# A change to a kernel

A Trainium2 kernel in Tile for eight cores. Each change is traced through the code before it is run; then its result is given, and at the end why.

## The inputs

From the reference program:

~~~python
kernel_name = 'mk_adaln_d1_jaxref_r4_8ba7d6'
~~~

The reference program's inputs, by name, type and shape, before any split over the cores:

~~~text
L0_attn_x: bfloat16 [1, 4096, 256]
L0_attn_Wq: bfloat16 [256, 256]
L0_attn_Wk: bfloat16 [256, 256]
L0_attn_Wv: bfloat16 [256, 256]
L0_attn_Wo: bfloat16 [256, 256]
L0_ffn_ln_scale: bfloat16 [256]
L0_ffn_ln_bias: bfloat16 [256]
L0_ffn_attn_w: bfloat16 [256, 256]
L0_ffn_attn_b: bfloat16 [256]
L0_ffn_gate_w: bfloat16 [8, 256]
L0_ffn_w1: bfloat16 [8, 256, 1024]
L0_ffn_b1: bfloat16 [8, 1024]
L0_ffn_w2: bfloat16 [8, 1024, 256]
L0_ffn_b2: bfloat16 [8, 256]
L0_ffn_next_w: bfloat16 [256, 256]
L0_ffn_next_b: bfloat16 [256]
L0_c: bfloat16 [1, 256]
L0_wmod: bfloat16 [256, 1536]
~~~

## The kernel

This version passes the check below. Parts that the changes do not touch are left out, as marked.

~~~python
import numpy as np
import ml_dtypes
import concourse.bass as bass
from concourse import mybir
FP32 = mybir.dt.float32
BF16 = mybir.dt.bfloat16
ALU = mybir.AluOpType
ACT = mybir.ActivationFunctionType
ENG = mybir.EngineType
AX = mybir.AxisListType
SHIFT = 48.0
DEN_MAX, DEN_MIN = 1e35, 1e-31
SCALE = 0.25
S, D, H, HD = 4096, 256, 16, 16
def input_shard_spec():
    return {}
def _consts():
    bf = ml_dtypes.bfloat16
    inv = 1.0 / 10000.0 ** (np.arange(0, HD, 2, dtype=np.float64) / HD)
    ang = np.arange(S, dtype=np.float64)[:, None] * inv[None, :]
    cos = np.repeat(np.cos(ang), 2, axis=1).T
    sin = np.repeat(np.sin(ang), 2, axis=1).T
    ktab = np.tile(np.concatenate([cos, sin], 0), (4, 1)).astype(np.float32)
    qtab = np.zeros((8, 128, 2, 512), np.float32)
    for i in range(8):
        qtab[i, :, 0] = np.tile(cos[:, i::8], (8, 1))
        qtab[i, :, 1] = np.tile(sin[:, i::8], (8, 1))
# ... lines 28 to 66 left out
    units, cur, room = [], [], 512
    for kt, lo, hi in segs:
# ... lines 69 to 79 left out
UNITS_A = _pack([(kt, 16 * kt, 512) for kt in range(32)])
UNITS_B = _pack(
    [(kt, 16 * kt, 384) for kt in range(24)] + [(kt, max(384, 16 * kt), 512) for kt in range(32)]
)
def kernel(tc, ins, outs):
# ... lines 85 to 88 left out
    ktab_d = nc.inline_tensor(ktab, name="ktab_c")
# ... lines 90 to 96 left out
    pid = nc.sync.partition_id()
# ... lines 98 to 105 left out
    ):
        early_cm = tc.sbuf_pool(name="early", bufs=1)
        ep = early_cm.__enter__()
        def psm(dt=FP32):
            return ps_m.tile([128, 512 if dt == FP32 else 1024], dt, name="m", tag="m")
        perm_t = cp.tile([128, 896], BF16, name="perm_t")
        ident = perm_t[:, 768:896]
        cT = cp.tile([128, 2], BF16, name="cT")
        wk_n = ep.tile([128, 2, 256], BF16, name="wk_n", tag="wkn")
        wq_n = ep.tile([128, 2, 256], BF16, name="wq_n", tag="wqn")
        wv_n = ep.tile([128, 2, 256], BF16, name="wv_n", tag="wvn")
        wmod = ep.tile([128, 2, 1536], BF16, name="wmod")
        x_own = cp.tile([128, 4, 256], BF16, name="x_own")
        xc = [None] * 8
        ct = [None] * 8
        qt_t = ep.tile([128, 2, 512], FP32, name="qt_t")
        mA_t = cp.tile([128, 128], BF16, name="mA_t")
        mI_t = cp.tile([128, 18], BF16, name="mI_t")
        ei_t = cp.tile([128, 2, 128], BF16, name="ei_t")
        idf = cp.tile([128, 128], FP32, name="idf")
        w1 = cp.tile([128, 8, 2, 1024], BF16, name="w1")
        b1p = cp.tile([128, 1024], BF16, name="b1p")
        b2p = cp.tile([128, 256], BF16, name="b2p")
        nbp = cp.tile([128, 256], BF16, name="nbp")
        one0 = cp.tile([128, 128], BF16, name="one0")
        lnsc = cp.tile([128, 2], BF16, name="lnsc")
        lnbi = cp.tile([128, 2], BF16, name="lnbi")
        attb = cp.tile([128, 2], BF16, name="attb")
        def ldw(t, name, eng):
            eng.dma_start(out=t[:], in_=ins[name].rearrange("(k p) d -> p k d", p=128))
        def ldx(c, eng=nc.sync):
            xc[c] = ep.tile([128, 4, 256], BF16, name=f"x{c}", tag="x", bufs=3)
            eng.dma_start(out=xc[c][:], in_=x[512 * c : 512 * c + 512, :].rearrange("(t p) d -> p t d", p=128))
        def ldct(c):
            ct[c] = ep.tile([128, 512], FP32, name=f"ct{c}", tag="ct", bufs=2)
            nc.sync.dma_start(out=ct[c][:], in_=ktab_d[:, 512 * c : 512 * c + 512])
        wm = ins["L0_wmod"].rearrange("(k p) d -> p k d", p=128)
        nc.sync.dma_start(
            out=x_own[:],
            in_=x.rearrange("(t p i) d -> i p t d", i=8, p=128)[bass.ds(pid, 1)].rearrange("i p t d -> p (i t) d"),
        )
        ldx(0, nc.scalar)
        ldw(wk_n, "L0_attn_Wk", nc.scalar)
        nc.sync.dma_start(out=perm_t[:], in_=perm_d[:, :])
        ldw(wq_n, "L0_attn_Wq", nc.scalar)
        nc.scalar.dma_start(out=cT[:], in_=ins["L0_c"][0, :].rearrange("(k p) -> p k", p=128))
        nc.scalar.dma_start(out=wmod[:, :, 0:512], in_=wm[:, :, 0:512])
        ldct(0)
        nc.sync.dma_start(out=qt_t[:], in_=qtab_d[bass.ds(pid, 1)].rearrange("i p a n -> p (i a) n"))
        ldw(wv_n, "L0_attn_Wv", nc.sync)
        nc.sync.dma_start(out=mA_t[:], in_=mA_d[bass.ds(pid, 1)].rearrange("i p n -> p (i n)"))
        nc.sync.dma_start(out=mI_t[:], in_=mI_d[:, :])
        ldx(1)
        ldct(1)
        ldx(2)
        def late_loads():
            nc.sync.dma_start(out=wmod[:, :, 512:1536], in_=wm[:, :, 512:1536])
            nc.sync.dma_start(out=idf[:], in_=idf_d[:, :])
            nc.sync.dma_start(out=ei_t[:], in_=ei_d[:, :, :])
            nc.sync.dma_start(out=b1p[0:8, :], in_=ins["L0_ffn_b1"][:, :])
            nc.sync.dma_start(out=b2p[0:8, :], in_=ins["L0_ffn_b2"][:, :])
            nc.sync.dma_start(out=nbp[0:1, :], in_=ins["L0_ffn_next_b"].rearrange("(o d) -> o d", o=1))
            for t, n in ((lnsc, "L0_ffn_ln_scale"), (lnbi, "L0_ffn_ln_bias"), (attb, "L0_ffn_attn_b")):
                nc.sync.dma_start(out=t[:], in_=ins[n].rearrange("(k p) -> p k", p=128))
        def load_w1():
            for e in range(8):
                nc.sync.dma_start(out=w1[:, e], in_=ins["L0_ffn_w1"][e].rearrange("(k p) h -> p k h", p=128))
        nhalf = cp.tile([128, 8], FP32, name="nhalf")
        nc.gpsimd.memset(nhalf[:], -0.5)
        onec = cp.tile([128, 1], BF16, name="onec")
        nc.gpsimd.memset(onec[:], 1.0)
        zer = cp.tile([128, 128], BF16, name="zer")
        nc.gpsimd.memset(zer[:], 0.0)
        c32 = cp.tile([128, 2], FP32, name="c32")
        ex = cp.tile([128, 2], FP32, name="ex")
        sc = cp.tile([128, 2], BF16, name="sc")
        nc.gpsimd.tensor_copy(out=c32[:], in_=cT[:])
        nc.scalar.activation(out=ex[:], in_=c32[:], func=ACT.Exp, scale=-1.0)
        par = cp.tile([128, 2], FP32, name="par")
        nc.gpsimd.tensor_copy(out=par[:], in_=mI_t[:, 16:18])
        modc = cp.tile([128, 4], FP32, name="modc")
        def silu():
            nc.vector.tensor_scalar(out=ex[:], in0=ex[:], scalar1=1.0, scalar2=None, op0=ALU.add)
            nc.vector.reciprocal(out=ex[:], in_=ex[:])
            nc.vector.tensor_mul(sc[:], c32[:], ex[:])
        def mod_cols():
            mps = psm()
            for m in range(4):
                for k in range(2):
                    nc.tensor.matmul(
                        mps[:, m : m + 1], lhsT=wmod[:, k, 128 * m : 128 * m + 128], rhs=sc[:, k : k + 1],
                        start=(k == 0), stop=(k == 1),
                    )
            nc.scalar.copy(out=modc[:, 0:2], in_=mps[:, 0:2])
            nc.scalar.activation(out=modc[:, 2:4], in_=mps[:, 2:4], func=ACT.Identity, bias=1.0)
        WK = ep.tile([128, 2, 512], BF16, name="WK")
        WQA = ep.tile([128, 2, 512], BF16, name="WQA")
        WQB = ep.tile([128, 2, 512], BF16, name="WQB")
        WV = ep.tile([128, 2, 256], BF16, name="WV")
        def wprep(dst, src, po, n, banks):
            for dk in range(2):
                for hf in range(2):
                    nc.tensor.matmul(
                        banks[dk][:, hf * n : hf * n + n], lhsT=src[:, hf, 128 * dk : 128 * dk + 128],
                        rhs=perm_t[:, po : po + n], start=True, stop=True,
                    )
            for dk in range(2):
                nc.scalar.copy(out=dst[:, dk, :], in_=banks[dk][:, 0 : 2 * n])
        def sbanks():
            sp = ps_s.tile([128, 2, 512], FP32, name="sp", tag="sp")
            return [sp[:, 0, :], sp[:, 1, :]]
        def rstd(mv, nt, name, pool):
            ve = pool.tile([128, nt], FP32, name="ve_" + name, tag=f"ve{nt}")
            rs = pool.tile([128, nt], FP32, name="rs_" + name, tag=f"rs{nt}")
            nc.vector.tensor_scalar(out=ve[:], in0=mv[:, :, 1], scalar1=1e-5, scalar2=None, op0=ALU.add)
            nc.gpsimd.tensor_tensor(out=rs[:], in0=ve[:], in1=nhalf[:, 0:nt], op=ALU.pow)
            return rs
        Z = {}
        def normed(src, name, key):
            st = wp.tile([128, 4, 6], FP32, name="st_" + name, tag="st4")
            mv = wp.tile([128, 4, 2], FP32, name="mv_" + name, tag="mv4")
            for t in range(2):
                nc.vector.bn_stats(out=st[:, t, :], in_=src[:, t, :])
            yield
            for t in range(2, 4):
                nc.vector.bn_stats(out=st[:, t, :], in_=src[:, t, :])
            for t in range(4):
                nc.vector.bn_aggr(out=mv[:, t, :], in_=st[:, t, :])
            rs = rstd(mv, 4, name, wp)
            yield
            z = ep.tile([128, 4, 256], BF16, name="z_" + name, tag="z4", bufs=3)
            Z[key] = z
            for t in range(4):
                nc.vector.tensor_scalar(
                    out=z[:, t, :], in0=src[:, t, :], scalar1=mv[:, t, 0:1], scalar2=rs[:, t : t + 1],
                    op0=ALU.subtract, op1=ALU.mult,
                )
                if t % 2:
                    yield
        def step(g):
            if g is not None:
                next(g, None)
        hT = [ep.tile([128, 2, 512], BF16, name=f"hT{c}", tag=f"hT{c}") for c in range(8)]
        hTo = ep.tile([128, 2, 512], BF16, name="hTo")
        def transp(z, dst, act=False):
            ps = psm(BF16)
            for dk in range(2):
                for t in range(4):
                    nc.tensor.transpose(
                        ps[:, dk * 512 + t * 128 : dk * 512 + t * 128 + 128], z[:, t, 128 * dk : 128 * dk + 128], ident
                    )
            for dk in range(2):
                if act:
                    nc.scalar.activation(
                        out=dst[:, dk, :], in_=ps[:, dk * 512 : dk * 512 + 512], func=ACT.Identity,
                        scale=modc[:, 2 + dk : 3 + dk], bias=modc[:, dk : dk + 1],
                    )
                else:
                    nc.vector.tensor_scalar(
                        out=dst[:, dk, :], in0=ps[:, dk * 512 : dk * 512 + 512],
                        scalar1=modc[:, 2 + dk : 3 + dk], scalar2=modc[:, dk : dk + 1], op0=ALU.mult, op1=ALU.add,
                    )
        KT = [[cp.tile([128, 512], BF16, name=f"KT{G}_{c}", tag=f"KT{G}_{c}") for c in range(8)] for G in range(4)]
        QT = [cp.tile([128, 2, 512], BF16, name=f"QT{G}", tag=f"QT{G}") for G in range(4)]
        VA = [cp.tile([128, 4, 16, 17], BF16, name=f"VA{c}", tag=f"VA{c}") for c in range(8)]
        def kproj(G, c):
            ps = psm()
            for dk in range(2):
                nc.tensor.matmul(
                    ps[:], lhsT=WK[:, dk, 128 * G : 128 * G + 128], rhs=hT[c][:, dk, :], start=(dk == 0), stop=(dk == 1)
                )
            nc.vector.tensor_tensor(out=KT[G][c][:], in0=ps[:], in1=ct[c][:], op=ALU.mult)
        def vproj(c, half):
            ps = psm()
            for tt in range(2):
                t = half * 2 + tt
                for dk in range(2):
                    nc.tensor.matmul(
                        ps[:, tt * 256 : tt * 256 + 256], lhsT=hT[c][:, dk, 128 * t : 128 * t + 128], rhs=WV[:, dk, :],
                        start=(dk == 0), stop=(dk == 1),
                    )
            nc.vector.tensor_copy(
                out=VA[c][:, 2 * half : 2 * half + 2, :, 0:16],
                in_=ps[:].rearrange("p (t h d) -> p t h d", t=2, h=16),
            )
        def qproj(G):
            pa, pb = psm(), psm()
            for w, ps in ((WQA, pa), (WQB, pb)):
                for dk in range(2):
                    nc.tensor.matmul(
                        ps[:], lhsT=w[:, dk, 128 * G : 128 * G + 128], rhs=hTo[:, dk, :], start=(dk == 0), stop=(dk == 1)
                    )
            ta = ep.tile([128, 512], FP32, name="ta", tag="ta")
            tb = ep.tile([128, 512], FP32, name="tb", tag="tb")
            nc.vector.tensor_tensor(out=ta[:], in0=pa[:], in1=qt_t[:, 0, :], op=ALU.mult)
            nc.vector.tensor_tensor(out=tb[:], in0=pb[:], in1=qt_t[:, 1, :], op=ALU.mult)
            tq = ep.tile([128, 512], BF16, name="tq", tag="tq")
            nc.vector.tensor_tensor(out=tq[:], in0=ta[:], in1=tb[:], op=ALU.add)
            for k in range(2):
                nc.vector.tensor_scalar(
                    out=QT[G][:, k, :], in0=tq[:], scalar1=par[:, k : k + 1], scalar2=None, op0=ALU.mult
                )
        nc.gpsimd.memset(VA[0][:, :, :, 16:17], 1.0)
        n0, no = normed(xc[0], "x0", 0), normed(x_own, "own", "own")
        wprep(WQA, wq_n, 256, 256, sbanks())
        ob0 = [ps_o.tile([128, 512], FP32, name=f"wt{k}", tag=f"ot{k}") for k in range(2)]
        wprep(WQB, wq_n, 512, 256, ob0)
        step(no)
        step(no)
        step(n0)
        silu()
        step(no)
        step(no)
        step(n0)
        mod_cols()
        transp(Z["own"], hTo, act=True)
        wprep(WK, wk_n, 0, 256, sbanks())
        step(n0)
        step(n0)
        transp(Z[0], hT[0])
        qproj(0)
        kproj(0, 0)
        wprep(WV, wv_n, 768, 128, sbanks())
        kproj(1, 0)
        qproj(1)
        n1 = normed(xc[1], "x1", 1)
        step(n1)
        step(n1)
        for t in (b1p, b2p, nbp, one0):
            nc.gpsimd.memset(t[:], 0.0)
        nc.gpsimd.memset(one0[0:1, :], 1.0)
        for c in range(1, 8):
            nc.gpsimd.memset(VA[c][:, :, :, 16:17], 1.0)
        late_loads()
        GA = cp.tile([128, 256], FP32, name="GA")
        SB = cp.tile([128, 256], FP32, name="SB")
        CB1 = cp.tile([128, 256], FP32, name="CB1")
        GB = cp.tile([128, 256], FP32, name="GB")
        WOP = cp.tile([128, 2, 256], BF16, name="WOP")
        WA = cp.tile([128, 2, 256], BF16, name="WA")
        WN = cp.tile([128, 2, 256], BF16, name="WN")
        def bg_mod():
            scb = ep.tile([128, 2, 128], BF16, name="scb")
            nc.vector.tensor_copy(out=scb[:], in_=sc[:].unsqueeze(2).to_broadcast([128, 2, 128]))
            tmp = ep.tile([128, 2, 256], FP32, name="gtmp")
            for i, (d0, d1) in enumerate(((GA, SB), (CB1, GB))):
                ps = psm()
                for k in range(2):
                    nc.tensor.matmul(
                        ps[:], lhsT=scb[:, k, :], rhs=wmod[:, k, 512 + 512 * i : 1024 + 512 * i],
                        start=(k == 0), stop=(k == 1),
                    )
                for j, d in enumerate((d0, d1)):
                    src = ps[:, 256 * j : 256 * j + 256]
                    if d is SB:
                        nc.vector.tensor_copy(out=d[:], in_=src)
                    elif d is CB1:
                        nc.vector.tensor_scalar(out=d[:], in0=src, scalar1=1.0, scalar2=None, op0=ALU.add)
                    else:
                        nc.vector.tensor_scalar(
                            out=tmp[:, 0, :], in0=src, scalar1=0.0, scalar2=2.0, op0=ALU.is_ge, op1=ALU.mult
                        )
                        nc.vector.tensor_scalar(
                            out=tmp[:, 1, :], in0=src, scalar1=-1.0, scalar2=None, op0=ALU.mult
                        )
                        nc.vector.tensor_tensor(out=tmp[:, 1, :], in0=tmp[:, 1, :], in1=src, op=ALU.max)
                        nc.vector.tensor_scalar(
                            out=tmp[:, 1, :], in0=tmp[:, 1, :], scalar1=0.25, scalar2=None, op0=ALU.max
                        )
                        nc.vector.scalar_tensor_tensor(
                            out=d[:], in0=tmp[:, 0, :], scalar=-1.0, in1=tmp[:, 1, :], op0=ALU.add, op1=ALU.mult
                        )
                yield
        def bg_wt(dst, src, gain):
            ps = psm(BF16)
            for k in range(2):
                for hf in range(2):
                    nc.tensor.transpose(
                        ps[:, k * 256 + hf * 128 : k * 256 + hf * 128 + 128], src[:, hf, 128 * k : 128 * k + 128], ident
                    )
            for k in range(2):
                if gain is None:
                    nc.vector.tensor_copy(out=dst[:, k, :], in_=ps[:, 256 * k : 256 * k + 256])
                else:
                    nc.vector.tensor_tensor(out=dst[:, k, :], in0=ps[:, 256 * k : 256 * k + 256], in1=gain[:], op=ALU.mult)
            yield
        attb32 = cp.tile([128, 2], FP32, name="attb32")
        lnsc32 = cp.tile([128, 2], FP32, name="lnsc32")
        avg = cp.tile([128, 128], BF16, name="avg")
        nc.gpsimd.tensor_copy(out=lnsc32[:], in_=lnsc[:])
        nc.gpsimd.tensor_copy(out=attb32[:], in_=attb[:])
        nc.gpsimd.memset(avg[:], 1.0 / 256)
        def bg_wa(src):
            ps = psm(BF16)
            for k in range(2):
                for hf in range(2):
                    nc.tensor.transpose(
                        ps[:, k * 256 + hf * 128 : k * 256 + hf * 128 + 128], src[:, hf, 128 * k : 128 * k + 128], ident
                    )
            wt = ep.tile([128, 2, 256], BF16, name="wa_t")
            nc.vector.tensor_copy(out=wt[:].rearrange("p k n -> p (k n)"), in_=ps[:, 0:512])
            ws = ep.tile([128, 2, 256], BF16, name="wa_s")
            for k in range(2):
                nc.vector.tensor_scalar(
                    out=ws[:, k, :], in0=wt[:, k, :], scalar1=lnsc32[:, k : k + 1], scalar2=None, op0=ALU.mult
                )
            yield
            pm = psm()
            for k in range(2):
                nc.tensor.matmul(pm[:, 0:256], lhsT=avg[:], rhs=ws[:, k, :], start=(k == 0), stop=(k == 1))
            for m in range(2):
                for k in range(2):
                    nc.tensor.matmul(
                        pm[:, 256 + m : 257 + m], lhsT=wt[:, k, 128 * m : 128 * m + 128], rhs=lnbi[:, k : k + 1],
                        start=(k == 0), stop=(k == 1),
                    )
            for k in range(2):
                nc.vector.tensor_tensor(out=WA[:, k, :], in0=ws[:, k, :], in1=pm[:, 0:256], op=ALU.subtract)
            nc.vector.tensor_tensor(out=attb32[:], in0=attb32[:], in1=pm[:, 256:258], op=ALU.add)
            yield
        def bg_chunk(c, nx):
            transp(Z[c], hT[c])
            step(nx)
            yield
            kproj(0, c)
            step(nx)
            yield
            vproj(c, 0)
            step(nx)
            yield
            vproj(c, 1)
            step(nx)
            yield
            kproj(1, c)
            yield
        def bg_all():
            vproj(0, 0)
            step(n1)
            yield
            vproj(0, 1)
            step(n1)
            yield
            for c in range(1, 8):
                if c + 2 < 8:
                    ldx(c + 2)
                if c + 1 < 8:
                    ldct(c + 1)
                nx = normed(xc[c + 1], f"x{c + 1}", c + 1) if c + 1 < 8 else None
                yield from bg_chunk(c, nx)
            ldct(0)
            load_w1()
            for G in (2, 3):
                qproj(G)
                yield
                kproj(G, 0)
                yield
        def bg_b():
            wo_n = ep.tile([128, 2, 256], BF16, name="wo_n", tag="wkn")
            wa_n = ep.tile([128, 2, 256], BF16, name="wa_n", tag="wqn")
            wn_n = ep.tile([128, 2, 256], BF16, name="wn_n", tag="wvn")
            ldw(wo_n, "L0_attn_Wo", nc.sync)
            ldw(wa_n, "L0_ffn_attn_w", nc.sync)
            ldw(wn_n, "L0_ffn_next_w", nc.sync)
            for c in range(1, 8):
                if c == 1:
                    ldct(1)
                if c < 7:
                    ldct(c + 1)
                for G in (2, 3):
                    kproj(G, c)
                    yield 1
                if c == 1:
                    for _ in bg_mod():
                        yield 1
                if c == 2:
                    for _ in bg_wt(WOP, wo_n, GA):
                        yield 1
                    for _ in bg_wa(wa_n):
                        yield 1
            for _ in bg_wt(WN, wn_n, None):
                yield 1
            early_cm.__exit__(None, None, None)
            late_cm = tc.sbuf_pool(name="late", bufs=1, reuse_waits="tile")
            lp = late_cm.__enter__()
            late.append(late_cm)
            late.append(lp)
            w2 = lp.tile([128, 8, 8, 256], BF16, name="w2")
            late.append(w2)
            for e in range(8):
                nc.sync.dma_start(out=w2[:, e], in_=ins["L0_ffn_w2"][e].rearrange("(k p) d -> p k d", p=128))
            ready.append(1)
        late = []
        ready = []
        OD = [cp.tile([128, 512], FP32, name=f"OD{G}", tag=f"OD{G}") for G in range(4)]
        bgq = []
        clock = [0]
        def add_bg(g):
            bgq.append([0, g])
        def bg():
            for ent in bgq:
                if ent[0] <= clock[0]:
                    try:
                        d = next(ent[1])
                        ent[0] = clock[0] + (d or 0)
                        return True
                    except StopIteration:
                        bgq.remove(ent)
                        return bg()
            return False
        def scores(unit, G, pr):
            sp = ps_s.tile([128, 2, 512], FP32, name="sp", tag="sp")
            off = 0
            offs = []
            for kt, lo, hi in unit:
                n = hi - lo
                c, kk = kt // 4, kt % 4
                diag = lo == 16 * kt
                for hh in range(2):
                    r = slice(64 * hh, 64 * hh + 64)
                    nc.tensor.matmul(
                        sp[:, hh, off : off + n], lhsT=KT[G][c][r, 128 * kk : 128 * kk + 128], rhs=QT[G][r, pr, lo:hi],
                        start=True, stop=not diag, skip_group_check=True,
                    )
                if diag:
                    for hh in range(2):
                        r = slice(64 * hh, 64 * hh + 64)
                        nc.tensor.matmul(
                            sp[:, hh, off : off + 16], lhsT=mA_t[r, :], rhs=mI_t[r, 0:16],
                            start=False, stop=True, skip_group_check=True,
                        )
                offs.append((kt, off, lo, hi))
                off += n
            pt = pp.tile([128, 2, 512], BF16, name="pt", tag="pt")
            nc.scalar.activation(out=pt[:, :, 0:off], in_=sp[:, :, 0:off], func=ACT.Exp, scale=SCALE, bias=-SHIFT)
            return (G, pr, offs, pt)
        def pv(ot, item):
            for n_i in range(len(item[0][2])):
                for G, pr, offs, pt in item:
                    kt, off, lo, hi = offs[n_i]
                    c, kk = kt // 4, kt % 4
                    for hh in range(2):
                        g = pr + 2 * hh
                        nc.tensor.matmul(
                            ot[G][32 * g : 32 * g + 17, lo:hi], lhsT=VA[c][:, kk, 4 * G + g, :],
                            rhs=pt[:, hh, off : off + hi - lo], start=False, stop=(kt == 31), skip_group_check=True,
                        )
        OT = {}
        pend = []
        def flush(hook):
            it = pend.pop(0)
            G = it[0][0]
            if G not in OT:
                OT[G] = ps_o.tile([128, 512], FP32, name=f"ot{G}", tag=f"ot{G % 2}")
                nc.tensor.matmul(
                    OT[G][:], lhsT=zer[:], rhs=KT[0][0][:], start=True, stop=False, skip_group_check=True
                )
            pv(OT, it)
            for kt, off, lo, hi in it[0][2]:
                if kt % 8 == 7 and lo // 128 == kt // 8:
                    t = kt // 8
                    nc.vector.tensor_copy(out=OD[G][:, 128 * t : 128 * t + 128], in_=OT[G][:, 128 * t : 128 * t + 128])
                    hook(G, t)
        def run_pass(units, groups, rate, hook, acc=0.0, slow=None):
            for unit in units:
                for G in groups:
                    clock[0] += 1
                    a = scores(unit, G, 0)
                    if len(pend) >= 2:
                        flush(hook)
                    acc += rate / 2
                    if acc >= 1:
                        acc -= 1
                        if slow is None or next(slow, 0) == 0:
                            bg()
                    elif slow is not None:
                        bg()
                    b = scores(unit, G, 1)
                    acc += rate / 2
                    if acc >= 1:
                        acc -= 1
                        if slow is None or next(slow, 0) == 0:
                            bg()
                    elif slow is not None:
                        bg()
                    pend.append([a, b])
        add_bg(bg_all())
        run_pass(UNITS_A, (0, 1), 1.25, lambda G, t: None, acc=-0.5)
        X2 = [cp.tile([128, 256], FP32, name=f"X2_{t}", tag=f"X2_{t}") for t in range(4)]
        XA = [cp.tile([128, 2, 128], BF16, name=f"XA_{t}", tag=f"XA_{t}") for t in range(4)]
        lim = cp.tile([128, 8], FP32, name="lim")
        def post(t, fast=False):
# ... lines 597 to 600 left out
            rec = wp.tile([128, 16], FP32, name="rec")
# ... lines 602 to 605 left out
            on = wp.tile([128, 16, 16], BF16, name="on")
# ... lines 607 to 613 left out
        def post_rest(t, on, fast):
# ... lines 615 to 618 left out
            onT = wp.tile([128, 256], BF16, name="onT")
# ... lines 620 to 627 left out
            st = wp.tile([128, 6], FP32, name="st1", tag="st1")
            mv = wp.tile([128, 1, 2], FP32, name="mv1", tag="mv1")
# ... lines 630 to 632 left out
            y = wp.tile([128, 256], FP32, name="y")
# ... lines 634 to 637 left out
            flb = wp.tile([128, 256], BF16, name="flb")
# ... lines 639 to 644 left out
            st2 = wp.tile([128, 6], FP32, name="st2", tag="st1")
            mv2 = wp.tile([128, 1, 2], FP32, name="mv2", tag="mv1")
# ... lines 647 to 649 left out
            flT = wp.tile([128, 256], BF16, name="flT")
# ... lines 651 to 660 left out
            xa = wp.tile([128, 256], BF16, name="xa")
# ... lines 662 to 681 left out
        HP = [None] * 4
# ... lines 683 to 697 left out
        def pre_ffn(t):
            yield from post(t)
            while not ready:
                yield 1
            HP[t] = late[1].tile([128, 2, 512], FP32, name=f"HP{t}", tag=f"HP{t}")
            for mh in range(2):
                ps = psm()
                ffn1_mm(t, mh, ps)
                nc.vector.tensor_copy(out=HP[t][:, mh, :], in_=ps[:])
                yield 1
        def hook(G, t):
            if G == 3:
                g = pre_ffn(t) if t < 2 else post(t, fast=(t == 3))
                if t < 3:
                    add_bg(g)
                posts.append(g)
        slow = bg_b()
        run_pass(UNITS_B, (2, 3), 0.85, hook, slow=slow)
        for _ in slow:
            pass
        while pend:
            flush(hook)
        late_cm, lp, w2 = late
        obA = lp.tile([128, 528], BF16, name="obA")
        ob = [obA[:, 256 * t : 256 * t + 256] for t in range(2)]
        ob += [lp.tile([128, 256], BF16, name=f"ob{t}", tag=f"ob{t}")[:] for t in (2, 3)]
        evA = lp.tile([128, 8, 528], BF16, name="evA")
        slot = [0]
        def pst(dt=FP32):
            slot[0] += 1
            n = 512 if dt == FP32 else 1024
            if slot[0] % 2:
                return psm(dt)
            k = (slot[0] // 2) % 2
            return ps_o.tile([128, n], dt, name="ox", tag=f"ot{k}")
        def ffn(t, lp=lp, w2=w2, ob=ob, act=False):
            hg = lp.tile([128, 8, 128], BF16, name="hg", tag="hg", bufs=3)
# ... lines 735 to 738 left out
            else:
                src = ps_s.tile([128, 2, 512], FP32, name="sp", tag="sp")
# ... lines 741 to 754 left out
            eo = wp.tile([128, 256], BF16, name="eo")
# ... lines 756 to 761 left out
            eoT = wp.tile([128, 256], BF16, name="eoT")
# ... lines 763 to 770 left out
            ge = wp.tile([128, 256], FP32, name="ge")
# ... lines 772 to 774 left out
            yield
        def gather(*moves):
            with tc.collective(
                replica_groups=[list(range(8))], shared_outs=[m[0] for m in moves], sems=len(moves)
            ) as cc:
# ... lines 780 to 783 left out
                for sem, inc, (dst, _, _) in zip(cc.sems, incs, moves):
                    cc.wait_inc(sem, inc, acquire=[dst])
            for _, _, rows in moves:
                for t, e in rows:
# ... lines 788 to 790 left out
        def drain(n):
            while bgq and n:
                clock[0] += 4
                bg()
                n -= 1
        def unsafe_columns():
            u = wp.tile([128, 8], FP32, name="unsafe")
            nc.gpsimd.tensor_scalar(out=u[:, 0:4], in0=lim[:, 0:4], scalar1=DEN_MAX, scalar2=None, op0=ALU.is_gt)
            nc.gpsimd.tensor_scalar(out=u[:, 4:8], in0=lim[:, 4:8], scalar1=DEN_MIN, scalar2=None, op0=ALU.is_lt)
            nc.gpsimd.tensor_copy(out=obA[:, 512:520], in_=u[:])
            nc.gpsimd.tensor_copy(out=obA[:, 520:528], in_=u[:])
        def unsafe_sum():
            ub = wp.tile([128, 1], BF16, name="ub")
            ui = wp.tile([1, 1], mybir.dt.int32, name="ui")
            nc.vector.tensor_reduce(out=ub[:], in_=evA[:, :, 512:528], axis=AX.XY, op=ALU.max)
            pu = psm()
            nc.tensor.matmul(pu[0:1, 0:1], lhsT=ub[:], rhs=onec[:], start=True, stop=True)
            nc.vector.tensor_scalar(out=ui[:], in0=pu[0:1, 0:1], scalar1=1.0, scalar2=None, op0=ALU.min)
            return ui
# ... lines 810 to 830 left out
        ev2 = lp.tile([128, 8, 256], BF16, name="ev2", tag="ev2")
        ev3 = lp.tile([128, 8, 256], BF16, name="ev3", tag="ev3")
# ... lines 833 to 845 left out
        with tc.If(unsafe > 0), tc.sbuf_pool(name="exact", bufs=1) as xp:
            w2x = xp.tile([128, 8, 8, 256], BF16, name="w2x")
            for e in range(8):
                nc.sync.dma_start(out=w2x[:, e], in_=ins["L0_ffn_w2"][e].rearrange("(k p) d -> p k d", p=128))
            mB_t = xp.tile([128, 2, 512], BF16, name="mB_t")
# ... lines 851 to 853 left out
            def exact_heads(t):
                onx = xp.tile([128, 16, 16], BF16, name="onx", tag="onx", bufs=2)
                for h in range(16):
                    G, g = divmod(h, 4)
                    r = slice(64 * (g // 2), 64 * (g // 2) + 64)
                    lq = QT[G][r, g % 2, 128 * t : 128 * t + 128]
                    mx = xp.tile([128, 4], FP32, name="mx", tag="mx", bufs=2)
                    nm = xp.tile([128, 1], FP32, name="nm", tag="nm", bufs=2)
                    def masked(j):
                        sp = ps_s.tile([128, 2, 512], FP32, name="sp", tag="sp")
                        for k in range(2):
                            nc.tensor.matmul(
                                sp[:, k, :], lhsT=lq, rhs=KT[G][2 * j + k][r, :], start=True, stop=True,
                                skip_group_check=True,
                            )
                        if j < t:
                            return sp
                        sm = xp.tile([128, 2, 512], FP32, name="sm", tag="sm", bufs=2)
                        nc.vector.tensor_tensor(out=sm[:], in0=sp[:], in1=mB_t[:], op=ALU.add)
                        return sm
                    for j in range(t + 1):
                        nc.vector.tensor_reduce(out=mx[:, j : j + 1], in_=masked(j)[:], axis=AX.XY, op=ALU.max)
                    nc.vector.tensor_reduce(out=nm[:], in_=mx[:, 0 : t + 1], axis=AX.X, op=ALU.max)
                    nc.vector.tensor_scalar(out=nm[:], in0=nm[:], scalar1=-SCALE, scalar2=None, op0=ALU.mult)
                    po = ps_o.tile([128, 512], FP32, name="pox", tag=f"ot{h % 2}")
                    for j in range(t + 1):
                        pe = pp.tile([128, 2, 512], BF16, name="pt", tag="pt")
# ... lines 881 to 887 left out
                        pT = pp.tile([128, 2, 512], BF16, name="pt", tag="pt")
                        nc.vector.tensor_copy(out=pT[:].rearrange("p a n -> p (a n)"), in_=pst_[:])
                        for m in range(8):
                            nc.tensor.matmul(
                                po[:, 0:17], lhsT=pT[:, m // 4, 128 * (m % 4) : 128 * (m % 4) + 128],
                                rhs=VA[2 * j + m // 4][:, m % 4, h, :], start=(j == 0 and m == 0),
                                stop=(j == t and m == 7),
                            )
                    rx = xp.tile([128, 1], FP32, name="rx", tag="rx", bufs=2)
                    nc.vector.reciprocal(out=rx[:], in_=po[:, 16:17])
                    nc.vector.tensor_scalar(
                        out=onx[:, h, :], in0=po[:, 0:16], scalar1=rx[:, 0:1], scalar2=None, op0=ALU.mult
                    )
                return onx
            for t in range(4):
                HP[t] = None
                for _ in post_rest(t, exact_heads(t), False):
                    pass
                obx = xp.tile([128, 256], BF16, name="obx", tag="obx", bufs=2)
                evx = xp.tile([128, 8, 256], BF16, name="evx", tag="evx", bufs=2)
# ... lines 908 to 911 left out
~~~

## The check

Each version is built for the chip and then run in the instruction-level simulator with its race detector on. The run must end, and the outputs must be finite and agree with the reference within bounds. A version can fail by a data race, a semaphore race, a deadlock, NaN or inf, wrong values, a read of memory that it has not written, or a refusal by the build. The simulator fills memory that was never written with NaN and refuses most reads of bytes that still belong to an earlier tile. Tile gives a tile its slot at its first write; tiles of one tag take their slots in the order in which the code first writes them, while other ready work may be reordered; a deadlock over slots is found when the kernel is built. The race detector takes semaphore waits and drains, with what follows from them, as order. Queue order serves between TensorE's matmuls and transposes, except in the row-tile case below; on another engine it does not order a compute instruction's write after an earlier compute instruction's read, whatever the distance. It also counts as data races, when nothing orders them, two engines on one PSUM bank and 32-partition quadrant, reads included; two matmuls from different row tiles of one tiling mode into one bank and quadrant; and two Pool instructions in which different Q7 cores both read or both write the same 16 partitions, the cores being counted from each operand's start partition. A wait on an engine's compute instruction covers its earlier compute instructions. Most reads of SBUF or PSUM bytes last written under another tensor's name are refused, padding included.

## Change 1, to the kernel above

~~~diff
--- before.py
+++ after.py
@@ -116,8 +116,8 @@
         wv_n = ep.tile([128, 2, 256], BF16, name="wv_n", tag="wvn")
         wmod = ep.tile([128, 2, 1536], BF16, name="wmod")
         x_own = cp.tile([128, 4, 256], BF16, name="x_own")
-        xc = [None] * 8
-        ct = [None] * 8
+        xc = {}
+        ct = {}
         qt_t = ep.tile([128, 2, 512], FP32, name="qt_t")
         mA_t = cp.tile([128, 128], BF16, name="mA_t")
         mI_t = cp.tile([128, 18], BF16, name="mI_t")
@@ -134,11 +134,13 @@
         def ldw(t, name, eng):
             eng.dma_start(out=t[:], in_=ins[name].rearrange("(k p) d -> p k d", p=128))
         def ldx(c, eng=nc.sync):
-            xc[c] = ep.tile([128, 4, 256], BF16, name=f"x{c}", tag="x", bufs=3)
-            eng.dma_start(out=xc[c][:], in_=x[512 * c : 512 * c + 512, :].rearrange("(t p) d -> p t d", p=128))
+            xc[c] = ep.tile([128, 4, 256], BF16, name=f"x{c}")
+            rows = x[512 * c : 512 * c + 512, :] if c != "k" else x.rearrange("(c r) d -> c r d", c=8)[bass.ds(pid, 1)].rearrange("c r d -> (c r) d")
+            eng.dma_start(out=xc[c][:], in_=rows.rearrange("(t p) d -> p t d", p=128))
         def ldct(c):
-            ct[c] = ep.tile([128, 512], FP32, name=f"ct{c}", tag="ct", bufs=2)
-            nc.sync.dma_start(out=ct[c][:], in_=ktab_d[:, 512 * c : 512 * c + 512])
+            ct[c] = ep.tile([128, 512], FP32, name=f"ct{c}")
+            cols = ktab_d[:, 512 * c : 512 * c + 512] if c != "k" else ktab_d[:, bass.ds(pid * 512, 512)]
+            nc.sync.dma_start(out=ct[c][:], in_=cols)
         wm = ins["L0_wmod"].rearrange("(k p) d -> p k d", p=128)
         nc.sync.dma_start(
             out=x_own[:],
@@ -155,9 +157,10 @@
         ldw(wv_n, "L0_attn_Wv", nc.sync)
         nc.sync.dma_start(out=mA_t[:], in_=mA_d[bass.ds(pid, 1)].rearrange("i p n -> p (i n)"))
         nc.sync.dma_start(out=mI_t[:], in_=mI_d[:, :])
+        ldx("k")
+        ldct("k")
         ldx(1)
         ldct(1)
-        ldx(2)
         def late_loads():
             nc.sync.dma_start(out=wmod[:, :, 512:1536], in_=wm[:, :, 512:1536])
             nc.sync.dma_start(out=idf[:], in_=idf_d[:, :])
@@ -245,7 +248,7 @@
         def step(g):
             if g is not None:
                 next(g, None)
-        hT = [ep.tile([128, 2, 512], BF16, name=f"hT{c}", tag=f"hT{c}") for c in range(8)]
+        hT = {c: ep.tile([128, 2, 512], BF16, name=f"hT{c}") for c in (0, 1, "k")}
         hTo = ep.tile([128, 2, 512], BF16, name="hTo")
         def transp(z, dst, act=False):
             ps = psm(BF16)
@@ -265,16 +268,24 @@
                         out=dst[:, dk, :], in0=ps[:, dk * 512 : dk * 512 + 512],
                         scalar1=modc[:, 2 + dk : 3 + dk], scalar2=modc[:, dk : dk + 1], op0=ALU.mult, op1=ALU.add,
                     )
-        KT = [[cp.tile([128, 512], BF16, name=f"KT{G}_{c}", tag=f"KT{G}_{c}") for c in range(8)] for G in range(4)]
+        KG = [cp.tile([128, 8, 512], BF16, name=f"KG{G}") for G in range(4)]
+        VG = cp.tile([128, 8, 4, 16, 17], BF16, name="VG")
+        KL = {(G, c): ep.tile([128, 512], BF16, name=f"KL{G}_{c}") for G in range(2) for c in range(2)}
+        KS = [ep.tile([128, 512], BF16, name=f"KS{G}") for G in range(4)]
+        VL = {c: ep.tile([128, 4, 16, 17], BF16, name=f"VL{c}") for c in (0, 1, "k")}
         QT = [cp.tile([128, 2, 512], BF16, name=f"QT{G}", tag=f"QT{G}") for G in range(4)]
-        VA = [cp.tile([128, 4, 16, 17], BF16, name=f"VA{c}", tag=f"VA{c}") for c in range(8)]
+        def keys(G, c):
+            return KL[G, c][:] if (G, c) in KL else KG[G][:, c, :]
+        def values(G, c):
+            return VL[c][:] if (G, c) in KL else VG[:, c]
         def kproj(G, c):
             ps = psm()
             for dk in range(2):
                 nc.tensor.matmul(
                     ps[:], lhsT=WK[:, dk, 128 * G : 128 * G + 128], rhs=hT[c][:, dk, :], start=(dk == 0), stop=(dk == 1)
                 )
-            nc.vector.tensor_tensor(out=KT[G][c][:], in0=ps[:], in1=ct[c][:], op=ALU.mult)
+            dst = KS[G] if c == "k" else KL[G, c]
+            nc.vector.tensor_tensor(out=dst[:], in0=ps[:], in1=ct[c][:], op=ALU.mult)
         def vproj(c, half):
             ps = psm()
             for tt in range(2):
@@ -285,7 +296,7 @@
                         start=(dk == 0), stop=(dk == 1),
                     )
             nc.vector.tensor_copy(
-                out=VA[c][:, 2 * half : 2 * half + 2, :, 0:16],
+                out=VL[c][:, 2 * half : 2 * half + 2, :, 0:16],
                 in_=ps[:].rearrange("p (t h d) -> p t h d", t=2, h=16),
             )
         def qproj(G):
@@ -305,7 +316,8 @@
                 nc.vector.tensor_scalar(
                     out=QT[G][:, k, :], in0=tq[:], scalar1=par[:, k : k + 1], scalar2=None, op0=ALU.mult
                 )
-        nc.gpsimd.memset(VA[0][:, :, :, 16:17], 1.0)
+        for c in (0, "k", 1):
+            nc.gpsimd.memset(VL[c][:, :, :, 16:17], 1.0)
         n0, no = normed(xc[0], "x0", 0), normed(x_own, "own", "own")
         wprep(WQA, wq_n, 256, 256, sbanks())
         ob0 = [ps_o.tile([128, 512], FP32, name=f"wt{k}", tag=f"ot{k}") for k in range(2)]
@@ -328,14 +340,12 @@
         wprep(WV, wv_n, 768, 128, sbanks())
         kproj(1, 0)
         qproj(1)
-        n1 = normed(xc[1], "x1", 1)
-        step(n1)
-        step(n1)
+        nk, n1 = normed(xc["k"], "xk", "k"), normed(xc[1], "x1", 1)
+        step(nk)
+        step(nk)
         for t in (b1p, b2p, nbp, one0):
             nc.gpsimd.memset(t[:], 0.0)
         nc.gpsimd.memset(one0[0:1, :], 1.0)
-        for c in range(1, 8):
-            nc.gpsimd.memset(VA[c][:, :, :, 16:17], 1.0)
         late_loads()
         GA = cp.tile([128, 256], FP32, name="GA")
         SB = cp.tile([128, 256], FP32, name="SB")
@@ -347,7 +357,7 @@
         def bg_mod():
             scb = ep.tile([128, 2, 128], BF16, name="scb")
             nc.vector.tensor_copy(out=scb[:], in_=sc[:].unsqueeze(2).to_broadcast([128, 2, 128]))
-            tmp = ep.tile([128, 2, 256], FP32, name="gtmp")
+            tmp = ep.tile([128, 2, 256], FP32, name="gtmp", tag="tb")
             for i, (d0, d1) in enumerate(((GA, SB), (CB1, GB))):
                 ps = psm()
                 for k in range(2):
@@ -402,9 +412,9 @@
                     nc.tensor.transpose(
                         ps[:, k * 256 + hf * 128 : k * 256 + hf * 128 + 128], src[:, hf, 128 * k : 128 * k + 128], ident
                     )
-            wt = ep.tile([128, 2, 256], BF16, name="wa_t")
+            wt = ep.tile([128, 2, 256], BF16, name="wa_t", tag="tq")
             nc.vector.tensor_copy(out=wt[:].rearrange("p k n -> p (k n)"), in_=ps[:, 0:512])
-            ws = ep.tile([128, 2, 256], BF16, name="wa_s")
+            ws = ep.tile([128, 2, 256], BF16, name="wa_s", tag="ta")
             for k in range(2):
                 nc.vector.tensor_scalar(
                     out=ws[:, k, :], in0=wt[:, k, :], scalar1=lnsc32[:, k : k + 1], scalar2=None, op0=ALU.mult
@@ -423,67 +433,74 @@
                 nc.vector.tensor_tensor(out=WA[:, k, :], in0=ws[:, k, :], in1=pm[:, 0:256], op=ALU.subtract)
             nc.vector.tensor_tensor(out=attb32[:], in0=attb32[:], in1=pm[:, 256:258], op=ALU.add)
             yield
-        def bg_chunk(c, nx):
-            transp(Z[c], hT[c])
-            step(nx)
-            yield
-            kproj(0, c)
-            step(nx)
-            yield
-            vproj(c, 0)
-            step(nx)
-            yield
-            vproj(c, 1)
-            step(nx)
-            yield
-            kproj(1, c)
-            yield
+        def share(*moves):
+            with tc.collective(
+                replica_groups=[list(range(8))], shared_outs=[m[0] for m in moves], sems=len(moves)
+            ) as cc:
+                incs = [
+                    cc.remote_dma_broadcast_einops(dst, src, remote_sem=sem, repeat="R p f -> S p R f")
+                    for sem, (dst, src) in zip(cc.sems, moves)
+                ]
+                for sem, inc, (dst, _) in zip(cc.sems, incs, moves):
+                    cc.wait_inc(sem, inc, acquire=[dst])
+        shared = []
         def bg_all():
             vproj(0, 0)
+            step(nk)
+            yield
+            vproj(0, 1)
+            step(nk)
+            yield
+            transp(Z["k"], hT["k"])
             step(n1)
             yield
-            vproj(0, 1)
+            kproj(0, "k")
             step(n1)
             yield
-            for c in range(1, 8):
-                if c + 2 < 8:
-                    ldx(c + 2)
-                if c + 1 < 8:
-                    ldct(c + 1)
-                nx = normed(xc[c + 1], f"x{c + 1}", c + 1) if c + 1 < 8 else None
-                yield from bg_chunk(c, nx)
-            ldct(0)
+            kproj(1, "k")
+            step(n1)
+            yield
+            vproj("k", 0)
+            step(n1)
+            yield
+            vproj("k", 1)
+            share(
+                (KG[0][:], KS[0][:]),
+                (VG[:].rearrange("p c t h d -> p c (t h d)"), VL["k"][:].rearrange("p t h d -> p (t h d)")),
+                (KG[1][:], KS[1][:]),
+            )
+            shared.append(1)
+            yield
+            transp(Z[1], hT[1])
+            yield
+            kproj(0, 1)
+            yield
+            vproj(1, 0)
+            yield
+            vproj(1, 1)
+            yield
+            kproj(1, 1)
+            yield
+            kproj(2, "k")
+            yield
+            kproj(3, "k")
+            share((KG[2][:], KS[2][:]), (KG[3][:], KS[3][:]))
             load_w1()
-            for G in (2, 3):
-                qproj(G)
-                yield
-                kproj(G, 0)
-                yield
-        def bg_b():
             wo_n = ep.tile([128, 2, 256], BF16, name="wo_n", tag="wkn")
             wa_n = ep.tile([128, 2, 256], BF16, name="wa_n", tag="wqn")
             wn_n = ep.tile([128, 2, 256], BF16, name="wn_n", tag="wvn")
             ldw(wo_n, "L0_attn_Wo", nc.sync)
             ldw(wa_n, "L0_ffn_attn_w", nc.sync)
             ldw(wn_n, "L0_ffn_next_w", nc.sync)
-            for c in range(1, 8):
-                if c == 1:
-                    ldct(1)
-                if c < 7:
-                    ldct(c + 1)
-                for G in (2, 3):
-                    kproj(G, c)
-                    yield 1
-                if c == 1:
-                    for _ in bg_mod():
-                        yield 1
-                if c == 2:
-                    for _ in bg_wt(WOP, wo_n, GA):
-                        yield 1
-                    for _ in bg_wa(wa_n):
-                        yield 1
-            for _ in bg_wt(WN, wn_n, None):
-                yield 1
+            yield
+            for G in (2, 3):
+                qproj(G)
+                yield
+            yield from bg_mod()
+            yield from bg_wt(WOP, wo_n, GA)
+            yield from bg_wa(wa_n)
+            yield from bg_wt(WN, wn_n, None)
+        def to_late():
             early_cm.__exit__(None, None, None)
             late_cm = tc.sbuf_pool(name="late", bufs=1, reuse_waits="tile")
             lp = late_cm.__enter__()
@@ -523,7 +540,7 @@
                 for hh in range(2):
                     r = slice(64 * hh, 64 * hh + 64)
                     nc.tensor.matmul(
-                        sp[:, hh, off : off + n], lhsT=KT[G][c][r, 128 * kk : 128 * kk + 128], rhs=QT[G][r, pr, lo:hi],
+                        sp[:, hh, off : off + n], lhsT=keys(G, c)[r, 128 * kk : 128 * kk + 128], rhs=QT[G][r, pr, lo:hi],
                         start=True, stop=not diag, skip_group_check=True,
                     )
                 if diag:
@@ -546,7 +563,7 @@
                     for hh in range(2):
                         g = pr + 2 * hh
                         nc.tensor.matmul(
-                            ot[G][32 * g : 32 * g + 17, lo:hi], lhsT=VA[c][:, kk, 4 * G + g, :],
+                            ot[G][32 * g : 32 * g + 17, lo:hi], lhsT=values(G, c)[:, kk, 4 * G + g, :],
                             rhs=pt[:, hh, off : off + hi - lo], start=False, stop=(kt == 31), skip_group_check=True,
                         )
         OT = {}
@@ -557,7 +574,7 @@
             if G not in OT:
                 OT[G] = ps_o.tile([128, 512], FP32, name=f"ot{G}", tag=f"ot{G % 2}")
                 nc.tensor.matmul(
-                    OT[G][:], lhsT=zer[:], rhs=KT[0][0][:], start=True, stop=False, skip_group_check=True
+                    OT[G][:], lhsT=zer[:], rhs=QT[0][:, 0, :], start=True, stop=False, skip_group_check=True
                 )
             pv(OT, it)
             for kt, off, lo, hi in it[0][2]:
@@ -565,8 +582,10 @@
                     t = kt // 8
                     nc.vector.tensor_copy(out=OD[G][:, 128 * t : 128 * t + 128], in_=OT[G][:, 128 * t : 128 * t + 128])
                     hook(G, t)
-        def run_pass(units, groups, rate, hook, acc=0.0, slow=None):
+        def run_pass(units, groups, rate, hook, acc=0.0):
             for unit in units:
+                while unit[-1][0] >= 8 and not shared:
+                    bg()
                 for G in groups:
                     clock[0] += 1
                     a = scores(unit, G, 0)
@@ -575,21 +594,15 @@
                     acc += rate / 2
                     if acc >= 1:
                         acc -= 1
-                        if slow is None or next(slow, 0) == 0:
-                            bg()
-                    elif slow is not None:
                         bg()
                     b = scores(unit, G, 1)
                     acc += rate / 2
                     if acc >= 1:
                         acc -= 1
-                        if slow is None or next(slow, 0) == 0:
-                            bg()
-                    elif slow is not None:
                         bg()
                     pend.append([a, b])
         add_bg(bg_all())
-        run_pass(UNITS_A, (0, 1), 1.25, lambda G, t: None, acc=-0.5)
+        run_pass(UNITS_A, (0, 1), 1.5, lambda G, t: None)
         X2 = [cp.tile([128, 256], FP32, name=f"X2_{t}", tag=f"X2_{t}") for t in range(4)]
         XA = [cp.tile([128, 2, 128], BF16, name=f"XA_{t}", tag=f"XA_{t}") for t in range(4)]
         lim = cp.tile([128, 8], FP32, name="lim")
@@ -711,10 +724,12 @@
                 if t < 3:
                     add_bg(g)
                 posts.append(g)
-        slow = bg_b()
-        run_pass(UNITS_B, (2, 3), 0.85, hook, slow=slow)
-        for _ in slow:
-            pass
+        while bgq:
+            bg()
+        while pend:
+            flush(lambda G, t: None)
+        to_late()
+        run_pass(UNITS_B, (2, 3), 2.0, hook)
         while pend:
             flush(hook)
         late_cm, lp, w2 = late
@@ -863,7 +878,7 @@
                         sp = ps_s.tile([128, 2, 512], FP32, name="sp", tag="sp")
                         for k in range(2):
                             nc.tensor.matmul(
-                                sp[:, k, :], lhsT=lq, rhs=KT[G][2 * j + k][r, :], start=True, stop=True,
+                                sp[:, k, :], lhsT=lq, rhs=KG[G][r, 2 * j + k, :], start=True, stop=True,
                                 skip_group_check=True,
                             )
                         if j < t:
@@ -890,7 +905,7 @@
                         for m in range(8):
                             nc.tensor.matmul(
                                 po[:, 0:17], lhsT=pT[:, m // 4, 128 * (m % 4) : 128 * (m % 4) + 128],
-                                rhs=VA[2 * j + m // 4][:, m % 4, h, :], start=(j == 0 and m == 0),
+                                rhs=VG[:, 2 * j + m // 4, m % 4, h, :], start=(j == 0 and m == 0),
                                 stop=(j == t and m == 7),
                             )
                     rx = xp.tile([128, 1], FP32, name="rx", tag="rx", bufs=2)
~~~

### Trace

1. Inventory, in diff order.
- `xc`, `ct` become dicts; `ldx`, `ldct` gain key `"k"` (rows and table columns of chunk `pid`) and lose their ring tags.
- Loads: chunks 0, k, 1; `ldx(2)` goes.
- `hT` shrinks to three; `KT`/`VA` become `KG`, `VG` (cp) and `KL`, `KS`, `VL` (ep); `keys`, `values` select between them.
- `kproj`, `vproj` write `KL`/`KS`/`VL`; ones memsets move to `VL`.
- Prologue steps `nk` twice, `n1` not at all.
- `gtmp`, `wa_t`, `wa_s` take tags `tb`, `tq`, `ta`.
- `share` broadcasts; `bg_all` is reordered; `bg_b` becomes `to_late`.
- `scores`, `pv`, the zeroing matmul and the exact path read new names.
- `run_pass` drops `slow`, gains a `shared` loop; rates are 1.5 and 2.0, pass A's `acc` is 0.
- Between passes, background work and `pend` are emptied.

2. Loads of `"k"`. Both use `nc.sync`, where `pid = nc.sync.partition_id()` lives. Rows are [512, 256] after the size-1 axis merges, then [128, 4, 256]; table columns are `bass.ds(pid * 512, 512)`, reaching 4096 at pid 7. Shapes match the destinations.

3. `normed` yields four times. `nk` gets two steps in the prologue and two in background calls 1 and 2, so `Z["k"]` is complete before `transp(Z["k"], hT["k"])` in call 3. `n1` gets calls 3 to 6 and `transp(Z[1], hT[1])` is call 8. The z ring of three is used own, 0, k, 1; the fourth takes own's slot, whose transpose came earlier. Closed.

4. Is `VL["k"]` complete when sent? The memset writes column 16 of all four tiles of keys; `vproj("k", 0)` and `vproj("k", 1)` write 0:16 of halves 0:2 and 2:4. The broadcast source is 4*16*17 = 1088 elements, and a `VG` slot has 1088. `KS` is 512 and a `KG` slot 512. Both are SBUF, so DMA may read them. Each `dst` is acquired in its own `wait_inc`. `gather` is partly left out, so nothing further is concluded about it.

5. Tags. `gtmp` is 2*256*4 = 2048 bytes, like `tb`; `wa_t` is 1024, like `tq`; `wa_s` is 1024 inside the 2048 of `ta`. All are first written after `qproj(3)` in the same generator, so no first write waits on a later one. Net early growth: KL 4096 + KS 4096 + VL 6528 + ct 2048 - hT 10240 - gtmp 2048 - wa 2048 = 2432 bytes. Pool counts left out prevent a total.

6. Readers in pass B. For G 2 and 3, `(G, c) in KL` is false, so keys come from `KG` and values from `VG`, both in cp. `while pend: flush(...)` emits every local `pv` before `to_late()` closes the early pool. Closed. The zeroing matmul uses `QT[0][:, 0, :]`, written by `qproj(0)`, finite times zero.

7. Does pass A meet a chunk above 1 too early? `while unit[-1][0] >= 8 and not shared: bg()` forces the first share, which is call 7. KG[0], KG[1] and VG are covered.

8. Chunk 1 is kt 4 to 7, which that loop does not cover. The only protection is the pace. Calls are: 1-2 `vproj(0)`, 3 transpose, 4-5 `kproj` k, 6-7 `vproj` k and share, 8 `transp(Z[1])`, 9 `kproj(0, 1)`, 10-11 `vproj(1)`, 12 `kproj(1, 1)`. At rate 1.5 each half adds 0.75. A unit's four halves give 0.75; 1.5 (call, 0.5); 1.25 (call, 0.25); 1.0 (call, 0). Thus three calls per unit, the first at the end of the G=0 iteration.

9. Which unit first holds kt 4? `_pack` is partly left out. Segment widths are 512, 496, 480, 464 for kt 0 to 3: 1952 columns. If segments are kept whole, kt 4 is in unit index 4, after 12 calls, and `KL[1, 1]` exists. If a segment is cut to fill `room` = 512, units 0 to 3 hold 2048 columns, so unit 3 ends with 96 columns of kt 4.

10. In the second case unit 3 starts after 9 calls. G=0 reads `KL[0, 1]`, written in call 9. Its iteration adds call 10, `vproj(1, 0)`. Then `scores(unit, 1, 0)` evaluates `keys(1, 1)`, that is `KL[1, 1]`, two calls before `kproj(1, 1)` writes it. No earlier line writes that tile under that name, so the matmul reads unwritten memory. Tile orders accesses as traced, and a later write cannot feed an earlier read.

11. Which packing fits the printed code? Total columns are 8448, or 16.5 units of 512. Old pass A used rate 1.25 and `acc=-0.5`: 17 cut units give 42 calls, and old `bg_all` had 2 + 35 + 4 = 41 steps. Whole segments in order would need 21 units and 52 calls, a loose fit. `unit[-1][0]` and `diag = lo == 16 * kt` also suit units cut across kt. In the old order, `kproj(1, 1)` was call 7, done before unit 3. This favours cutting but does not prove it.

12. The values under cutting: unit 3's G=0 item is flushed at unit 4, after 12 calls; `VL[1]` is finished in call 11. Only the key of G=1 is late. `VL[0]` is finished by call 2, before its first flush in unit 1. Closed.

13. Remaining places. The exact path reads `KG[G][r, 2 * j + k, :]` and `VG[:, c, m % 4, h, :]`, filled for all eight chunks by the shares. `w1` loading and the weight reloads reuse wkn, wqn, wvn after their preparation matmuls. No fault is found.

14. Weighing. The riskiest read is `KL[1, 1]` in unit 3 of pass A. It is early by two calls if units are filled to 512, as the old rate suggests, and just in time if segments stay whole. The printed pace supports the first more. The forecast is a read of memory never written, with the uncertainty lying in `_pack`.

Verdict before the run: it reads memory that it has not written, or goes out of bounds (chance of passing: 32 in 100).

### Result

The version read memory that it had not written, or went out of bounds.

~~~text
concourse.bass_interp.WorkerFailure: Worker process crashed during simulation: 1 (exit code 1), 7 (exit code 1)
Worker 1 raised RuntimeError: Attempt to read data for sbuf tensor KL1_1_191 (id: 56) accessed memory that's uninitialized
(The other workers' errors are in this exception's `raised`, and on stderr.)
~~~

## Trying a fix

Step 10 found this fault. `KL1_1_191` in worker 1's message is `KL[1, 1]`, read by `scores` for G=1 before `kproj(1, 1)`; 191 and id 56 are labels. A repair must finish call 12 before any unit reaches kt 4, however the left-out packing cuts segments.

~~~diff
--- before.py
+++ after.py
@@ -481,4 +481,5 @@
             yield
             kproj(1, 1)
+            shared.append(1)
             yield
             kproj(2, "k")
@@ -585,5 +586,5 @@
         def run_pass(units, groups, rate, hook, acc=0.0):
             for unit in units:
-                while unit[-1][0] >= 8 and not shared:
+                while unit[-1][0] >= 4 and len(shared) < 2:
                     bg()
                 for G in groups:
~~~

The loop now runs background calls until both marks exist, so `KL[0, 1]`, `KL[1, 1]`, `VL[1]` and the first share precede every unit reaching kt 4. The generator always reaches the second mark, so the loop ends. No tile is added, and the build already accepted the space. The risk is a second fault hidden so far: the remote writes into `KG` and `VG`, or the early pool's reuse while shares still read their sources. That leaves success likely but open. Chance of passing: 73 in 100.

The patched version passed the check.

The run confirms that the two marks close the early read, and the check finds no second fault; the patched version was not run on a chip. The patch cures the fault and keeps the whole change. At the first unit with kt 4 it also finishes `kproj(1, 1)` and both halves of `VL[1]` before the scores of G=0, which need only `KL[0, 1]`, so it gives up some interleaving there. The statement that a repair must finish call 12 before any unit reaches kt 4 is therefore stricter than the fault requires: finishing it before the scores of G=1 in that unit is enough for `KL[1, 1]`. No printed line needs the same mend.

## Why change 1 failed

The rule comes from the code and the check: a read takes its data only from writes traced before it, and a matmul's read of memory never written is refused. Before the change, `kproj(1, 1)` was background step seven; at rate 1.25 with `acc=-0.5`, seven calls are made before unit 3 and an eighth before its G=1 scores, so the key is ready with one call to spare if units are cut to 512 columns. After the change only ten calls precede those scores, and `kproj(1, 1)` is call twelve.

On a chip (not run) the matmul would take whatever bytes lie in that slot as keys: wrong attention, not only a checker's objection.

The trace in hindsight. The forecast was right, and steps 8 to 10 decided it. Step 9's cut case rested on the left-out `_pack`. The result excludes whole segments filled in order, where unit index 4 would have followed twelve calls; it does not print the exact cut. The patched version works with either packing, because its guard goes by kt and not by the unit's index.

Step 13 can be read as counting `w1` among the loads that reuse wkn, wqn and wvn; `w1` has its own tile in `cp`, and only `wo_n`, `wa_n` and `wn_n` take those tags. Nothing follows from that wording.

To carry over. When producers become steps of a background generator paced by a rate, count the calls made before each consumer is issued, for every tile, and check that a guard on later chunks also covers the nearer ones.
